# A change to a kernel

A Trainium2 kernel in raw Bass. Each change is traced through the code before it is run; then its result is given, and at the end why.

## The inputs

The reference program's inputs, by name, type and shape:

~~~text
L0_attn_x: float32 [4, 256, 512]
L0_attn_Wq: float32 [512, 512]
L0_attn_Wk: float32 [128, 512]
L0_attn_Wv: float32 [128, 512]
L0_attn_Wo: float32 [512, 512]
L0_ffn_W1: float32 [512, 2048]
L0_ffn_fc1_bias: float32 [2048]
L0_ffn_W2: float32 [2048, 512]
L0_ffn_fc2_bias: float32 [512]
L1_attn_w_qkv: float32 [768, 512]
L1_attn_b_qkv: float32 [768]
L1_attn_w_dense: float32 [512, 512]
L1_attn_b_dense: float32 [512]
L1_ffn_w12: float32 [1024, 512]
L1_ffn_b12: float32 [1024]
L1_ffn_w3: float32 [512, 512]
L1_ffn_b3: float32 [512]
~~~

## The kernel

This version passes the check below. Parts that the changes do not touch are left out, as marked.

~~~python
from contextlib import ExitStack
import numpy as np
import concourse.bass as bass
from concourse import mybir
F32 = mybir.dt.float32
F32R = mybir.dt.float32r
BF16 = mybir.dt.bfloat16
ALU = mybir.AluOpType
ACT = mybir.ActivationFunctionType
AX = mybir.AxisListType
P = 128
B, T, D = 4, 256, 512
HD = 16
NH, NKV = 32, 8
REP = NH // NKV
KT = D // P
QKV = (NH + 2 * NKV) * HD
S = 4
UH = NH // S
TT = T // P
# ... lines 21 to 28 stand in the diff
CHUNKS = (2048 // P, 512 // P)
PIECE = 512
# ... lines 31 to 42 stand in the diff
def slot_of(n):
    return n % RING
def half_tiles(L, h):
# ... lines 46 to 51 stand in the diff
    done, k, upto = 0.0, 0, 0.0
    for slot, w in zip(slots, weights):
        upto += total * w / sum(weights)
        done += sum(map(cost, slot))
        while k < len(fill) and (cost(fill[k]) == 0 or done + cost(fill[k]) / 2 <= upto):
            slot.append(fill[k])
            done += cost(fill[k])
            k += 1
    slots[-1] += fill[k:]
    return slots
def followers(x):
    if x[0] == "xn":
        return [(1, ("drain", x))]
    if x[0] == "qkv" and direct(x):
        return [(1, ("drain", x)), (1, ("store",) + x[1:])]
    if x[0] == "qkv":
        return [(1, ("drain", x)), (2, ("turn", x)), (4, ("round", x)), (4, ("store",) + x[1:])]
# ... lines 69 to 71 left out
    if x[0] == "up" and x[1] == 1:
        c = x[2]
        if x[3] == 0:
# ... lines 75 to 98 stand in the diff
    return [("split", L, what, k) for k in ks]
def start_slots():
    o = [[("stats", 0, 0), ("root", 0, 0), ("rstd", 0, 0), ("ln", 0)] + split(0, "attn", 4, 5)]
# ... lines 102 to 143 stand in the diff
    if u < LU - 1:
        p = u + 1
        fill += parts(("up", 0, 2 * p, 0)) + parts(("up", 0, 2 * p + 1, 0))
    else:
        c, j = divmod(u - (LU - 1), 2)
# ... lines 149 to 205 left out
    slots = start_slots()
# ... lines 207 to 219 left out
    return None
def work_banks(order, wk):
    bank, before, user = {}, {}, {}
# ... lines 223 to 229 stand in the diff
            bank[x], before[x] = k, user.get(k)
# ... lines 231 to 237 stand in the diff
    return bank, before
def direct(x):
    return x[0] == "qkv" and x[1] < B
def emptied_by(step):
    if step[0] in ("m", "mt", "v", "wo") or step[0] == "qkv" and not direct(step):
        return step
    if step[0] == "drain" and (step[1][0] == "xn" or direct(step[1])):
# ... lines 245 to 256 left out
def build(nc, x_in, attn_w, up_w, down_w, up_b, qkv_b, out_b, rope, out):
    order = program_order()
    wk = numbered(order, "m", "mt", "xn", "qkv", "v", "wo", "down")
    em = {x: k for k, x in enumerate(y for y in map(emptied_by, order) if y and y[0] != "up" and (y[0] != "qkv" or direct(y)))}
    cp = numbered(order, "xn", "qkv")
    sp = numbered(order, "split")
    lows = [x[1] for x in order if x[0] == "low"]
# ... lines 264 to 269 stand in the diff
    hips = {x: k for k, x in enumerate(x for x in order if x[0] == "qkv" and x[1] >= B)}
    rounds = {x: k for k, x in enumerate(x[1] for x in order if x[0] == "round")}
    bank_of, before = work_banks(order, wk)
# ... lines 273 to 279 left out
    for x in order:
        if adds_to(x):
            final[adds_to(x)] = x
# ... lines 283 to 290 stand in the diff
        def sem(name):
            return ctx.enter_context(nc.semaphore(name))
        banks = ctx.enter_context(nc.psum_tensor("banks", [P, 8, 512], F32))
# ... lines 294 to 297 left out
        w_up = sb("w_up", [P, 2, 2, PIECE], F32R)
        w_down = sb("w_down", [P, 2, 2, PIECE], F32R)
        hid = sb("hid", [P, HID, 2, 512], F32R)
# ... lines 301 to 313 stand in the diff
        o_div = sb("o_div", [P, T])
        o_t = sb("o_t", [P, T])
        ctxT = sb("ctxT", [P, 2, S, T], F32R)
        qkv_v = sb("qkv_v", [P, 2, T])
# ... lines 318 to 323 left out
        ones = sb("ones", [P, P], F32R)
        ident = sb("ident", [P, P])
        identb = sb("identb", [P, P], BF16)
        mask_qk = sb("mask_qk", [P, P], BF16)
# ... lines 328 to 331 left out
        rs0 = sb("rs0", [P, NT])
        rs1 = sb("rs1", [P, NT])
        rstd = sb("rstd", [P, NT])
# ... lines 335 to 340 stand in the diff
        bias_split = sem("bias_split")
        raw_loaded = [sem(f"raw_loaded{k}") for k in range(RAW)]
        hi_split = sem("hi_split")
# ... lines 344 to 349 left out
        wk_filled = sem("wk_filled")
        wk_copied = sem("wk_copied")
        wk_emptied = sem("wk_emptied")
        staged = [sem(f"staged{k}") for k in range(2)]
        q_loaded = [sem(f"q_loaded{k}") for k in range(RING)]
        k_loaded = [sem(f"k_loaded{k}") for k in range(2)]
        m_loaded = [sem(f"m_loaded{k}") for k in range(RING)]
        st_filled = sem("st_filled")
        exp_done = sem("exp_done")
        mask_done = sem("mask_done")
# ... lines 360 to 371 left out
        up_done = sem("up_done")
        gate_done = sem("gate_done")
        full_done = sem("full_done")
# ... lines 375 to 382 stand in the diff
        def wait_fill_read(eng, x):
            if x[0] == "qkv" and not direct(x):
                eng.wait_ge(wk_copied, cp[x] + 1)
            elif x[0] == "up" and x[1] == 1 and x[3] == 0:
                eng.wait_ge(gate_done, x[2] + 1)
            elif x[0] == "up":
                eng.wait_ge(full_done, hids["hidden", x[1], x[2]] + 1)
            else:
                eng.wait_ge(wk_emptied, em[x] + 1)
        def wait_low_part(eng, x):
            if x in lo_dve:
# ... lines 394 to 399 stand in the diff
            eng.wait_ge(wk_filled, wk[("down",) + c_pair + (HT - 1,)] + 1)
        def chunk_at(k):
            return (0, k) if k < 2 * CHUNKS[0] else (1, k - 2 * CHUNKS[0])
        def stat_tiles(x):
            return range(TT * x[2], TT * x[2] + TT)
        def piece(L, what, k):
            if what == "attn":
                if k < 6:
                    to = [w_qkv[:, h, k // 2, 2 * (k % 2):2 * (k % 2) + 2, :].rearrange("p k n -> p (k n)") for h in range(2)]
                else:
                    to = [w_out[:, h, k - 6, :] for h in range(2)]
                return attn_w[L][:, k * PIECE:(k + 1) * PIECE], to
            if what == "up":
                c, j = (k, 0) if L == 0 else divmod(k, 2)
                slot = k % 2
                return up_w[L][c % CHUNKS[L]][:, j * PIECE:(j + 1) * PIECE], [w_up[:, slot, h, :] for h in range(2)]
            return down_w[L][k % CHUNKS[L]], [w_down[:, k % 2, h, :] for h in range(2)]
        def wait_weights_free(eng, L, what, k):
            if what == "attn" and L == 1:
                x = ("qkv", B - 1, k // 2) if k < 6 else ("wo", B - 1, 1)
                eng.wait_ge(wk_filled, wk[x] + 1)
            if what == "up":
                k += 2 * CHUNKS[0] * L
                if k >= 2:
                    eng.wait_ge(up_done, k - 1)
            if what == "down":
                k += 2 * CHUNKS[0] * L
# ... lines 427 to 433 stand in the diff
            def load_x(b):
                sp_.dma_start(x_res[:, TT * b:TT * b + TT, :],
                              x_in[b].rearrange("(t p) d -> p t d", p=P)).then_inc(x_loaded[b], 16)
            load_x(0)
            sp_.wait_ge(raw_loaded[1], 16)
            load_x(1)
            for dst, src in ((table[:, :, :], rope), (bias_qkv[:, :], qkv_b), (bias_up[:, :], up_b)):
                sp_.dma_start(dst, src).then_inc(c_loaded, 16)
            for x in order:
                if x[0] == "load_bias":
# ... lines 444 to 449 stand in the diff
                    if direct(("qkv", n, pair)):
# ... lines 451 to 490 stand in the diff
                if x[0] == "out":
                    tile = x[1]
                    wait_tile_sum(sp_, final[1, tile])
                    sp_.dma_start(out[tile // TT, (tile % TT) * P:(tile % TT) * P + P, :],
                                  x_res[:, tile, :]).then_inc(out_done, 16)
            sp_.wait_ge(out_done, 16 * NT)
        @block.gpsimd
        def _(pool):
            pieces = [x for x in order if x[0] == "split"]
            def load(k):
                if k >= RAW:
                    wait_low_part(pool, pieces[k - RAW])
                src, _ = piece(*pieces[k][1:])
                pool.dma_start(raw[:, k % RAW, :], src).then_inc(raw_loaded[k % RAW], 16)
            load(0)
            load(1)
            nc.gpsimd.memset(ident[:, :], 0.0).then_inc(made, 1)
            pool.wait_ge(made, 1)
            nc.gpsimd.affine_select(out=ident[:, :], in_=ident[:, :], compare_op=ALU.not_equal, fill=1.0,
                                    base=0, pattern=[[-1, P]], channel_multiplier=1).then_inc(made, 1)
            pool.wait_ge(made, IDENT)
# ... lines 512 to 535 stand in the diff
            done = [(made, ALL_MADE)]
            def in_order():
                pool.wait_ge(*done[0])
            for x in order:
                if x[0] == "low":
                    x = x[1]
                    k = sp[x]
                    if x in lo_pool:
                        _, to = piece(*x[1:])
                        pool.wait_ge(hi_split, k + 1)
                        in_order()
                        nc.gpsimd.tensor_tensor(to[1], raw[:, k % RAW, :], to[0].bitcast(F32),
                                                ALU.subtract).then_inc(lo_split_pool, 1)
                        done[0] = (lo_split_pool, lo_pool[x] + 1)
# ... lines 550 to 562 stand in the diff
                    pool.wait_ge(ctx_hi, u + 1)
                    in_order()
                    nc.gpsimd.tensor_tensor(ctxT[:, 1, s, :], o_t[:, :], ctxT[:, 0, s, :].bitcast(F32),
                                            ALU.subtract).then_inc(ctx_lo, 1)
                    done[0] = (ctx_lo, u + 1)
                if x[0] == "drain" and x[1][0] == "qkv" and not direct(x[1]):
                    x = x[1]
                    _, n, pair = x
# ... lines 571 to 576 left out
                    nc.gpsimd.tensor_tensor(rot_a[:, 0:w, :], qkv_v[:, 0:w, :],
                                            table[:, 0:1, :].to_broadcast([P, w, T]), ALU.mult).then_inc(rot_cos, 1)
                    done[0] = (rot_cos, hips[x] + 1)
                if x[0] == "round":
                    x = x[1]
                    _, n, pair = x
# ... lines 583 to 590 left out
        def _(pe):
            def work(x):
                if before[x]:
                    wait_fill_read(pe, before[x])
                return bank_of[x]
# ... lines 596 to 600 left out
            for step in order:
# ... lines 602 to 608 left out
                if x[0] == "xn":
                    _, n, t = x
                    k = work(x)
                    pe.wait_ge(ln_done, TT * n + t + 1)
                    for c in range(KT):
                        mm = nc.tensor.transpose(banks[:, k, c * P:c * P + P], xn[:, t, c * P:c * P + P], ident[:, :])
                    mm.then_inc(wk_filled, 1)
                if x[0] == "qkv":
                    _, n, pair = x
                    k = work(x) if opens else bank_of[x]
                    if opens:
                        pe.wait_ge(wk_emptied, em[("xn", n, 1)] + 1)
                        wait_low_part(pe, ("split", n // B, "attn", 2 * pair + 1))
                    for j, c in mine([(j, c) for j in range(2) for c in range(KT)]):
                        mm = three(banks[:, k, j * T:j * T + T],
                                   lambda h: w_qkv[:, h, pair, c, j * P:j * P + P], lambda h: xnT[:, slot_of(n), h, c, :],
                                   c == 0, c == KT - 1)
                    if closes:
                        mm.then_inc(wk_filled, 1)
                if x[0] == "v":
                    n = x[1]
                    k = work(x)
                    pe.wait_ge(wk_copied, cp[("qkv", n, 2)] + 1)
                    for t in range(TT):
# ... lines 633 to 693 stand in the diff
                        pe.wait_ge(wk_emptied, em[("v", n)] + 1)
                    for g in range(4):
                        o = banks[32 * g:32 * g + 32, PV_BANK, :]
                        p_ = probs[:, 4 * t + g, :]
# ... lines 698 to 700 left out
                        mm = nc.tensor.matmul(o, v_sb[:, t, 4 * f + g, :], p_, start=t == 0, stop=t == 1,
                                              skip_group_check=True)
                    mm.then_inc(pv_done, 1)
                if x[0] == "wo":
                    _, n, t = x
                    k = work(x) if opens else bank_of[x]
                    pe.wait_ge(ctx_lo, S * n + part + 1)
                    if opens:
                        wait_low_part(pe, ("split", n // B, "attn", 9))
                    for s in mine(range(S)):
                        mm = three(banks[:, k, :], lambda h: ctxT[:, h, s, t * P:t * P + P],
                                   lambda h: w_out[:, h, s, :], s == 0, s == S - 1)
                    if closes:
                        mm.then_inc(wk_filled, 1)
                if x[0] == "up":
                    _, L, c, j = x
                    n0, n1 = sorted((B * L + 2 * (c // CHUNKS[L]), B * L + 2 * (c // CHUNKS[L]) + 1), key=slot_of)
                    a, b_ = slot_of(n0), slot_of(n1)
                    slot = (c + j) % 2 if L == 0 else j
# ... lines 720 to 748 left out
        def _(act):
            for x in order:
                if x[0] == "split":
                    k = sp[x]
                    _, to = piece(*x[1:])
# ... lines 754 to 762 left out
                if x[0] == "xn":
                    _, n, t = x
                    act.wait_ge(wk_filled, wk[x] + 1)
                    if n >= RING and t == 0:
                        m = n - RING
                        act.wait_ge(wk_filled, max(wk[("qkv", m, j)] for j in range(3)) + 1)
                        act.wait_ge(up_done, ups[up_last[m // B, m % B // 2]] + 1)
                    nc.scalar.copy(xnT[:, slot_of(n), 0, :, t * P:t * P + P],
                                   banks[:, bank_of[x], :].rearrange("p (k t) -> p k t", k=KT)).then_inc(wk_copied, 1)
                if x[0] == "qkv":
                    _, n, pair = x
                    k = stg[("store", n, pair)]
                    w = 2 if pair < 2 else 1
                    bank = banks[:, bank_of[x], :].rearrange("p (j t) -> p j t", j=2)
# ... lines 777 to 783 stand in the diff
                        if hips[x]:
                            act.wait_ge(rot_cos, hips[x])
# ... lines 786 to 789 left out
                    if pair == 2:
                        if n > 1:
                            act.wait_ge(wk_filled, wk[("v", n - 2)] + 1)
# ... lines 793 to 797 left out
                if x[0] == "round":
                    x = x[1]
                    _, n, pair = x
# ... lines 801 to 820 stand in the diff
                    n, s, f = unit(u)
                    act.wait_ge(o_back, u + 1)
                    if n and s == 0:
                        act.wait_ge(wk_filled, wk[("wo", n - 1, 1)] + 1)
                    nc.scalar.copy(ctxT[:, 0, s, :], o_t[:, :]).then_inc(ctx_hi, 1)
                if x[0] == "hidden" and x[1] == 0:
                    c = x[2]
                    bank = banks[:, bank_of["up", 0, c, 0], :]
                    act.wait_ge(up_done, ups["up", 0, c, 0] + 1)
# ... lines 830 to 835 left out
                    nc.scalar.activation(hid[:, c % HID, 0, :], bank, ACT.Gelu_apprx_tanh, bias=bias).then_inc(hi_done, 1)
                    nc.scalar.activation(hid_f[:, c % 2, :], bank, ACT.Gelu_apprx_tanh, bias=bias).then_inc(full_done, 1)
# ... lines 838 to 856 left out
        def _(dve):
# ... lines 858 to 862 left out
            for x in order:
# ... lines 864 to 931 left out
                if x[0] == "turn":
# ... lines 933 to 936 left out
                    nc.vector.tensor_tensor(rot_b[:, 0:w, :], rot_b[:, 0:w, :], rot_a[:, 0:w, :],
                                            ALU.add).then_inc(rot_done, 1)
                if x[0] == "bias":
                    nc.vector.tensor_copy(identb[:, :], ident[:, :]).then_inc(identb_made, 1)
# ... lines 941 to 944 left out
                if x[0] == "v":
                    n = x[1]
                    dve.wait_ge(wk_filled, wk[x] + 1)
                    if n == 0:
                        dve.wait_ge(made, ONES_V)
                    if n:
                        dve.wait_ge(pv_done, 2 * S * n)
                    nc.vector.tensor_copy(v_sb[:, :, :, 0:HD],
# ... lines 953 to 973 stand in the diff
                    if k == 0:
                        dve.wait_ge(pv_done, 2 * u + 2)
                        if u:
                            dve.wait_ge(o_divided, u)
                        nc.vector.transpose(o_tok[:, :], banks[:, PV_BANK, :]).then_inc(o_turned, 1)
                    by = o_tok[:, :].rearrange("p (r q c) -> p r q c", r=2, q=8)
                    if k == 1:
                        dve.wait_ge(o_turned, u + 1)
                        nc.vector.reciprocal(o_rec[:, :].rearrange("p (r q) -> p r q", r=2), by[:, :, :, HD]).then_inc(o_inverted, 1)
# ... lines 983 to 1002 left out
                if x[0] == "hidden" and x[1] == 1:
                    _, L, c = x
                    k = hids[x]
                    dve.wait_ge(gate_done, c + 1)
                    dve.wait_ge(up_done, ups[("up", 1, c, 1)] + 1)
# ... lines 1008 to 1010 left out
                    nc.vector.scalar_tensor_tensor(out=hid_f[:, 1, :], in0=banks[:, bank_of["up", 1, c, 1], :],
                                                   scalar=bias_up[:, cc:cc + 1], in1=hid_f[:, 0, :],
                                                   op0=ALU.add, op1=ALU.mult).then_inc(full_done, 1)
                if x[0] == "hidden_lo":
                    _, L, c = x
# ... lines 1016 to 1020 left out
                        wait_pair_used(dve, (m_, c_ // 2))
                    nc.vector.tensor_tensor(hid[:, c % HID, 1, :], hid_f[:, c % 2 if L == 0 else 1, :], hid[:, c % HID, 0, :].bitcast(F32),
# ... lines 1023 to 1032 stand in the diff
        return w.T.reshape(KT, P, -1).transpose(1, 0, 2)
    block = (REP + 2) * HD
    w0 = np.concatenate([i["L0_attn_Wq"][q_rows(lambda h: h * HD)], i["L0_attn_Wk"][kd(lambda g: g * HD)],
                         i["L0_attn_Wv"][gd(lambda g: g * HD)]])
# ... lines 1037 to 1046 left out
    down1 = i["L1_ffn_w3"].T.reshape(CHUNKS[1], P, D)
    up_b = np.concatenate([i["L0_ffn_fc1_bias"].reshape(-1, P), i["L1_ffn_b12"].reshape(-1, P)]).T
    zero = np.zeros(D, np.float32)
    out_b = np.stack([np.stack([i["L0_ffn_fc2_bias"], i["L1_ffn_b3"]]), np.stack([zero, i["L1_attn_b_dense"]])])
# ... lines 1051 to 1057 stand in the diff
            "down0": c(down0), "down1": c(down1), "up_b": c(up_b), "qkv_b": c(i["L1_attn_b_qkv"][rows1].reshape(-1, P).T),
            "out_b": c(out_b), "rope": c(rope)}
def kernel(**inputs):
# ... lines 1061 to 1070 left out
~~~

## The check

Each version is built for the chip and then run in the instruction-level simulator with its race detector on. The run must end, and the outputs must be finite and agree with the reference within bounds. A version can fail by a data race, a semaphore race, a deadlock, NaN or inf, wrong values, a read of memory that it has not written, or a refusal by the build. The simulator fills memory that was never written with NaN and refuses most reads of bytes that still belong to an earlier tile.

## Change 1, to the kernel above

~~~diff
--- before.py
+++ after.py
@@ -21,8 +21,11 @@
 NT = B * TT
 LU = B * S
 UNITS = 2 * LU
-ROWS = 96
-MROW = 96
+HALF = 64
+ROWS = 48
+MROW = 48
+SOON = -1
+STEPS = 4
 EPS = 1e-5
 SCALES = (1.0 / 4.0, 1.0 / 16.0)
 MASKED = -1e38
@@ -31,12 +34,15 @@
 RAW = 4
 RING = 3
 ST_BANKS = (0, 1)
-WORK_BANKS = (2, 3, 4, 5, 7)
+MAX_BANKS = (2, 3)
+WORK_BANKS = (4, 5, 7)
 PV_BANK = 6
 HID = 4
 HT = 4
-COST = {"up": 681, "down": 681, "wo": 693, "qkv": 363, "xn": 440, "v": 220, "st": 233, "m": 250, "mt": 110, "pv": 995}
+COST = {"up": 681, "down": 681, "wo": 693, "qkv": 363, "xn": 440, "v": 220, "st": 330, "m": 240, "mt": 110, "pv": 995}
 def halves(x):
+    if x[0] == "m":
+        return 1 if x[1] < LU else 2
     return {"up": 4, "down": 2, "wo": 4, "qkv": 8}.get(x[0], 1)
 def parts(x):
     return [("part", x, p) for p in range(halves(x) - 1)] + [x]
@@ -46,6 +52,8 @@
     ns = sorted((B * L + 2 * h, B * L + 2 * h + 1), key=slot_of)
     return [TT * (n % B) + t for n in ns for t in range(TT)]
 def cost(x):
+    if x[0] == "part" and x[1][0] == "m":
+        return 300
     return COST.get((x[1] if x[0] == "part" else x)[0], 0)
 def spread(slots, fill, weights):
     total = sum(map(cost, fill)) + sum(cost(x) for slot in slots for x in slot)
@@ -75,24 +83,29 @@
             return [(0, ("gate", c))]
         return [(0, ("hidden", 1, c)), (2, ("hidden_hi", 1, c)), (3, ("hidden_lo", 1, c))]
     if x[0] == "down":
-        return [(1, ("add",) + x[1:])]
+        return [(SOON, ("add",) + x[1:])]
     if x[0] == "split":
         return [(1, ("low", x))]
     return []
 def with_followers(slots):
     due = [[] for _ in range(len(slots) + 5)]
-    o = []
+    soon, o = [], []
     for g, slot in enumerate(slots):
-        head = [k for k, x in enumerate(slot) if x[0] in ("st", "m")]
+        head = [k for k, x in enumerate(slot) if x[0] in ("st", "m", "pv")]
         cut = head[-1] + 1 if head else 0
         for x in slot[:cut] + due[g] + slot[cut:]:
             o.append(x)
+            if cost(x):
+                o += soon
+                soon = []
             for d, y in followers(x):
                 if d == 0:
                     o.append(y)
+                elif d == SOON:
+                    soon.append(y)
                 else:
                     due[g + d].append(y)
-    for left in due[len(slots):]:
+    for left in due[len(slots):] + [soon]:
         o += left
     return o
 def split(L, what, *ks):
@@ -102,42 +115,40 @@
     o += [[("xn", 0, 0), ("xn", 0, 1)] + split(0, "attn", 0, 1)]
     o += [[("stats", 0, 1), ("root", 0, 1), ("rstd", 0, 1), ("ln", 1)]]
     o += [parts(("qkv", 0, 2)) + split(0, "attn", 2, 3)]
-    o += [parts(("qkv", 0, 0)) + [("load_k", 0, 0), ("load_k", 0, 1)]]
+    o += [parts(("qkv", 0, 0)) + [("load_k", 0)]]
     o += [[("xn", 1, 0), ("xn", 1, 1), ("load_q", 0), ("load_q", 1)] + split(0, "up", 0, 1)]
     o += [parts(("qkv", 0, 1)) + [("v", 0)]]
     o += [parts(("up", 0, 0, 0)) + [("load_q", 2), ("load_bias",)]]
-    ms = spread([[("m", 0, i)] for i in range(8)], parts(("qkv", 1, 2)), [1] * 8)
+    ms = spread([[("m", 0, j)] for j in range(STEPS)], parts(("qkv", 1, 2)), [1] * STEPS)
     later = parts(("up", 0, 1, 0)) + parts(("qkv", 1, 0)) + [("bias",)]
-    ms += spread([[("m", 1, i)] for i in range(4)], later, [1] * 4)
-    ms[8] += [("mt", 0), ("mrow", 0)]
-    ms[9] += split(0, "up", 2, 3)
-    ms[10] += split(0, "down", 0, 1)
+    ms += spread([[("m", 1, 0)], [("m", 1, 1)], [], []], later, [1] * 4)
+    ms[4] += [("mt", 0), ("mrow", 0)]
+    ms[5] += split(0, "up", 2, 3)
+    ms[6] += split(0, "down", 0, 1)
     return o + ms
 def unit_slots(u):
     L, v = divmod(u, LU)
     n, s = divmod(u, S)
     b = n - B * L
-    slots = [[("st", u, i)] for i in range(8)]
-    for i in range(8):
-        if i < 4 and u + 1 < UNITS:
-            slots[i].append(("m", u + 1, i + 4))
-        if i >= 4 and u + 2 < UNITS:
-            slots[i].append(("m", u + 2, i - 4))
+    slots = [[] for _ in range(8)]
+    for j in range(STEPS):
+        w, i = (u + 1, j + 2) if j < 2 else (u + 2, j - 2)
+        maxima = parts(("m", w, i)) if w < UNITS else []
+        slots[2 * j] += maxima[:-1] + [("st", u, j)] + maxima[-1:]
+    if u > 0:
+        slots[0].append(("pv", u - 1, 1))
+    slots[4].append(("pv", u, 0))
     if s == 2 and n + 1 < 2 * B:
-        slots[0].append(("load_k", n + 1, 0))
-    if s == 0 and n > 0:
-        slots[0].append(("load_k", n, 1))
+        slots[0].append(("load_k", n + 1))
     if 0 < u < UNITS - 2:
         slots[0].append(("load_q", u + 2))
     if u > 0:
-        slots[1].append(("pv", u - 1, 1))
-        slots[2].append(("norm", u - 1, 0))
-        slots[3] += [("norm", u - 1, 1), ("norm", u - 1, 2)]
-        slots[4].append(("norm", u - 1, 3))
-        slots[5].append(("ctx", u - 1))
+        slots[1].append(("norm", u - 1, 0))
+        slots[2] += [("norm", u - 1, 1), ("norm", u - 1, 2)]
+        slots[3].append(("norm", u - 1, 3))
+        slots[4].append(("ctx", u - 1))
     if u + 1 < UNITS:
-        slots[5] += [("mt", u + 1), ("mrow", u + 1)]
-    slots[5].append(("pv", u, 0))
+        slots[4] += [("mt", u + 1), ("mrow", u + 1)]
     if s == 0 and n > 0:
         slots[2].append(("v", n))
     fill = []
@@ -223,7 +234,10 @@
     taken, recent = set(), list(WORK_BANKS)
     for step in order:
         x = step[1] if step[0] == "part" else step
-        if (x in wk or x[0] == "up") and x not in bank:
+        if x[0] == "m":
+            bank[x], before[x] = MAX_BANKS, user.get(MAX_BANKS)
+            user[MAX_BANKS] = x
+        elif (x in wk or x[0] == "up") and x not in bank:
             k = [k for k in recent if k not in taken][0]
             recent.remove(k)
             recent.append(k)
@@ -231,7 +245,7 @@
             user[k] = x
             taken.add(k)
         y = emptied_by(step)
-        if y:
+        if y and y[0] != "m":
             taken.remove(bank[y])
             recent.remove(bank[y])
             recent.append(bank[y])
@@ -264,6 +278,7 @@
     lo_dve = {x: k for k, x in enumerate(x for x in lows if low_on_dve(x))}
     lo_pool = {x: k for k, x in enumerate(x for x in lows if not low_on_dve(x))}
     stg = numbered(order, "store")
+    stores = [2 if x[2] < 2 else 1 for x in order if x[0] == "store"]
     stt = numbered(order, "stats")
     ups = numbered(order, "up")
     hids = numbered(order, "hidden")
@@ -283,8 +298,8 @@
     up_last = {}
     for x in ups:
         up_last[x[1], x[2] // CHUNKS[x[1]]] = x
-    qscr = nc.dram_tensor("q_parts", (2 * B, S, 2 * HD, UH * T), F32, kind="Internal").ap()
-    kscr = nc.dram_tensor("k_parts", (2 * B, 4, HD, NKV * T), F32, kind="Internal").ap()
+    qscr = nc.dram_tensor("q_parts", (2 * B, S, 2, P, T), F32, kind="Internal").ap()
+    kscr = nc.dram_tensor("k_parts", (2 * B, 2, P, T), F32, kind="Internal").ap()
     with ExitStack() as ctx:
         def sb(name, shape, dt=F32):
             return ctx.enter_context(nc.sbuf_tensor(name, shape, dt))
@@ -301,13 +316,13 @@
         hid_f = sb("hid_f", [P, 2, 512])
         xn = sb("xn", [P, TT, D])
         xnT = sb("xnT", [P, RING, 2, KT, T], F32R)
-        q_sb = sb("q_sb", [P, RING, UH, T], F32R)
-        k_sb = sb("k_sb", [P, NKV, T], F32R)
+        q_sb = sb("q_sb", [P, RING, UH // 2, T], F32R)
+        k_sb = sb("k_sb", [P, 2, NKV // 2, T], F32R)
         v_t = sb("v_t", [P, 2, T])
         v_sb = sb("v_sb", [P, TT, NKV, 2 * HD])
         stage = sb("stage", [P, 2, 2, 2, T], F32R)
         probs = sb("probs", [P, 8, 512])
-        neg_max = sb("neg_max", [P, S, UH, TT])
+        neg_max = sb("neg_max", [P, S, 2, 2, 2, TT])
         max_t = sb("max_t", [TT * UH, 2, P], F32R)
         o_tok = sb("o_tok", [P, 2 * T])
         o_rec = sb("o_rec", [P, 16])
@@ -335,6 +350,7 @@
         bias_raw = probs[:, 6:8, :]
         x_loaded = [sem(f"x_loaded{b}") for b in range(B)]
         bias_loaded = sem("bias_loaded")
+        ones_loaded = sem("ones_loaded")
         c_loaded = sem("c_loaded")
         made = sem("made")
         identb_made = sem("identb_made")
@@ -375,8 +391,8 @@
         hi_done = sem("hi_done")
         lo_done = sem("lo_done")
         out_done = sem("out_done")
-        def st_index(u, i):
-            return 8 * u + i
+        def st_index(u, j):
+            return STEPS * u + j
         def unit(u):
             n, s = divmod(u, S)
             return n, s, s // 2
@@ -394,6 +410,8 @@
                 eng.wait_ge(lo_split_dve, lo_dve[x] + 1)
             else:
                 eng.wait_ge(lo_split_pool, lo_pool[x] + 1)
+        def wait_stored(eng, k):
+            eng.wait_ge(staged[k % 2], 16 * sum(stores[i] for i in range(k % 2, k + 1, 2)))
         def wait_tile_sum(eng, x):
             eng.wait_ge(wk_emptied, em[x if x[0] == "wo" else ("down",) + x[1:]] + 1)
         def wait_pair_used(eng, c_pair):
@@ -427,7 +445,7 @@
                 if k >= 2:
                     L0, c0 = chunk_at(k - 2)
                     wait_pair_used(eng, (L0, c0 // 2))
-        IDENT, Q_ZERO, ONES_V, ZEROED, ALL_MADE, EARLY = 2, 7, 8, 9, 12, 9
+        IDENT, ONES_V, ZEROED, ONES, ALL_MADE, EARLY = 2, 3, 4, 5, 7, 9
         block = ctx.enter_context(nc.Block())
         @block.sync
         def _(sp_):
@@ -444,6 +462,10 @@
                     sp_.wait_ge(made, ZEROED)
                     for row in (0, 32):
                         sp_.dma_start(bias_raw[row:row + 2, :, :], out_b).then_inc(bias_loaded, 16)
+                    sp_.wait_ge(made, ONES)
+                    for row in (MROW, HALF + MROW):
+                        sp_.dma_start(k_sb[row:row + 1, :, :, :].rearrange("o a c t -> o (a c t)").bitcast(F32),
+                                      ones[0:2 * NKV // 2 * T // P, :].bitcast(F32)).then_inc(ones_loaded, 16)
                 if x[0] == "store":
                     _, n, pair = x
                     k = stg[x]
@@ -451,40 +473,41 @@
                         sp_.wait_ge(wk_emptied, em[("qkv", n, pair)] + 1)
                     else:
                         sp_.wait_ge(staged_lo, rounds[("qkv", n, pair)] + 1)
-                    if pair < 2:
-                        for j in range(2):
-                            dst = qscr[n, 2 * pair + j].rearrange("(h d) (g t) -> (d g) h t", h=2, g=UH)
-                            sp_.dma_start(dst, stage[:, k % 2, :, j, :].bitcast(F32)).then_inc(staged[k % 2], 16)
-                    else:
-                        for j in range(2):
-                            dst = kscr[n].rearrange("(h e) d (g t) -> e (d g) h t", e=2, g=NKV)[j]
-                            sp_.dma_start(dst, stage[:, k % 2, :, 0, :].bitcast(F32)).then_inc(staged[k % 2], 16)
+                    for j in range(2 if pair < 2 else 1):
+                        dst = qscr[n, 2 * pair + j] if pair < 2 else kscr[n]
+                        sp_.dma_start(dst.rearrange("h q t -> q h t"),
+                                      stage[:, k % 2, :, j, :].bitcast(F32)).then_inc(staged[k % 2], 16)
                 if x[0] == "load_q":
                     u = x[1]
                     n, s, f = unit(u)
                     k = stg[("store", n, f)]
-                    sp_.wait_ge(staged[k % 2], 32 * (k // 2 + 1))
+                    wait_stored(sp_, k)
                     if u >= RING:
-                        sp_.wait_ge(st_filled, st_index(u - RING, 7) + 1)
-                    for e in range(2):
-                        sp_.dma_start(q_sb[32 * e:32 * e + 32, u % RING, :, :].rearrange("p g t -> p (g t)").bitcast(F32),
-                                      qscr[n, s]).then_inc(q_loaded[u % RING], 16)
+                        sp_.wait_ge(st_filled, st_index(u - RING, STEPS - 1) + 1)
+                    rows = qscr[n, s].rearrange("h (e a d c) t -> a (h e) d (c t)", e=2, a=2, c=4)
+                    for a in range(2):
+                        to = q_sb[HALF * a:HALF * a + ROWS, u % RING, :, :].rearrange("p c t -> p (c t)").bitcast(F32)
+                        sp_.dma_start(to[0:2 * HD], rows[a]).then_inc(q_loaded[u % RING], 16)
+                        sp_.dma_start(to[2 * HD:], rows[a, 0:2]).then_inc(q_loaded[u % RING], 16)
                 if x[0] == "load_k":
-                    _, n, f = x
-                    k = stg[("store", n, 2)]
-                    sp_.wait_ge(staged[k % 2], 32 * (k // 2 + 1))
-                    if n:
-                        sp_.wait_ge(st_filled, st_index(S * (n - 1) + 2 * f + 1, 7) + 1)
-                    g = slice(4 * f * T, (4 * f + 4) * T)
-                    sp_.dma_start(k_sb[0:4 * HD, 4 * f:4 * f + 4, :].rearrange("p g t -> p (g t)").bitcast(F32),
-                                  kscr[n].rearrange("q d x -> (q d) x")[:, g]).then_inc(k_loaded[f], 16)
+                    n = x[1]
+                    wait_stored(sp_, stg[("store", n, 2)])
+                    if n > 1:
+                        sp_.wait_ge(st_filled, st_index(S * (n - 1) - 1, STEPS - 1) + 1)
+                    rows = kscr[n].rearrange("h (e a d c) t -> a (h e) d (c t)", e=2, a=2, c=4)
+                    for a in range(2):
+                        to = k_sb[HALF * a:HALF * a + ROWS, n % 2, :, :].rearrange("p c t -> p (c t)").bitcast(F32)
+                        sp_.dma_start(to[0:HD], rows[a, 0:2]).then_inc(k_loaded[n % 2], 16)
+                        sp_.dma_start(to[HD:], rows[a]).then_inc(k_loaded[n % 2], 16)
                 if x[0] == "mrow":
                     u = x[1]
                     sp_.wait_ge(wk_emptied, em[("mt", u)] + 1)
                     if u >= RING:
-                        sp_.wait_ge(st_filled, st_index(u - RING, 7) + 1)
-                    sp_.dma_start(q_sb[MROW:MROW + 1, u % RING, :, :].rearrange("o h t -> o (h t)").bitcast(F32),
-                                  max_t[:, u % 2, :].bitcast(F32)).then_inc(m_loaded[u % RING], 16)
+                        sp_.wait_ge(st_filled, st_index(u - RING, STEPS - 1) + 1)
+                    for a in range(2):
+                        row = HALF * a + MROW
+                        sp_.dma_start(q_sb[row:row + 1, u % RING, :, :].rearrange("o c t -> o (c t)").bitcast(F32),
+                                      max_t[8 * a:8 * a + 8, u % 2, :].bitcast(F32)).then_inc(m_loaded[u % RING], 16)
                     if u == 0:
                         load_x(2)
                         load_x(3)
@@ -512,24 +535,16 @@
             pool.wait_ge(x_loaded[0], 16)
             load(2)
             load(3)
-            nc.gpsimd.memset(k_sb[64:ROWS, :, :].bitcast(F32), 0.0).then_inc(made, 1)
-            pool.wait_ge(made, 3)
-            load(4)
-            load(5)
-            nc.gpsimd.memset(k_sb[MROW:MROW + 1, :, :].bitcast(F32), 1.0).then_inc(made, 1)
-            pool.wait_ge(made, 4)
-            for k in range(RING):
-                load(6 + k)
-                nc.gpsimd.memset(q_sb[64:ROWS, k, :, :].bitcast(F32), 0.0).then_inc(made, 1)
-                pool.wait_ge(made, 5 + k)
+            for k in range(4, EARLY):
+                load(k)
             nc.gpsimd.memset(v_sb[:, :, :, :], 1.0).then_inc(made, 1)
             pool.wait_ge(made, ONES_V)
             nc.gpsimd.memset(bias_raw[:, :, :], 0.0).then_inc(made, 1)
             pool.wait_ge(made, ZEROED)
             nc.gpsimd.memset(ones[:, :].bitcast(F32), 1.0).then_inc(made, 1)
-            pool.wait_ge(made, 10)
+            pool.wait_ge(made, ONES)
             nc.gpsimd.memset(mask_qk[:, :], 0.0).then_inc(made, 1)
-            pool.wait_ge(made, 11)
+            pool.wait_ge(made, ONES + 1)
             nc.gpsimd.affine_select(out=mask_qk[:, :], in_=mask_qk[:, :], compare_op=ALU.is_ge, fill=MASKED,
                                     base=0, pattern=[[-1, P]], channel_multiplier=1).then_inc(made, 1)
             pool.wait_ge(made, ALL_MADE)
@@ -550,13 +565,14 @@
                     if EARLY <= k + RAW < len(pieces):
                         load(k + RAW)
                 if x[0] == "st" and x[1] >= LU:
-                    _, u, i = x
-                    tri = probs[:, i, 0:512 if i < 4 else 2 * P].rearrange("p (r t) -> p r t", r=2)[:, :, 0:P]
-                    pool.wait_ge(exp_done, st_index(u, i) + 1)
+                    _, u, j = x
+                    t = j // 2
+                    tri = probs[:, 2 * j:2 * j + 2, 0:2 * P if t else 512].rearrange("p a (r t) -> p a r t", r=2)[:, :, :, 0:P]
+                    pool.wait_ge(exp_done, st_index(u, j) + 1)
                     in_order()
                     nc.gpsimd.affine_select(out=tri, in_=tri, compare_op=ALU.is_ge, fill=0.0, base=0,
-                                            pattern=[[0, 2], [1, P]], channel_multiplier=-1).then_inc(mask_done, 1)
-                    done[0] = (mask_done, st_index(u - LU, i) + 1)
+                                            pattern=[[0, 2], [0, 2], [1, P]], channel_multiplier=-1).then_inc(mask_done, 1)
+                    done[0] = (mask_done, st_index(u - LU, j) + 1)
                 if x[0] == "ctx":
                     u = x[1]
                     n, s, f = unit(u)
@@ -633,61 +649,62 @@
                         mm = nc.tensor.transpose(banks[:, k, t * P:t * P + P], v_t[:, n % 2, t * P:t * P + P], ident[:, :])
                     mm.then_inc(wk_filled, 1)
                 if x[0] == "m":
-                    _, u, i = x
+                    _, u, j = x
                     n, s, f = unit(u)
-                    t, g = divmod(i, 4)
-                    k = work(x)
-                    if x == ("m", 0, 0):
-                        pe.wait_ge(made, Q_ZERO)
-                    if x == ("m", LU, 0):
-                        pe.wait_ge(identb_made, 1)
-                    if i == 0:
-                        pe.wait_ge(q_loaded[u % RING], 32 * (u // RING + 1))
-                        pe.wait_ge(k_loaded[f], 16 * (n + 1))
-                    w = T if n < B or t == 1 else P
-                    for r in range(2):
-                        mm = nc.tensor.matmul(banks[:, k, r * T:r * T + w],
-                                              q_sb[0:ROWS, u % RING, 2 * g + r, t * P:t * P + P], k_sb[0:ROWS, 4 * f + g, 0:w],
-                                              start=r == 0, stop=n < B and r == 1, skip_group_check=True)
-                    if n >= B:
-                        diagonal = banks[:, k, :].rearrange("p (r t) -> p r t", r=2)[:, :, t * P:t * P + P]
-                        mm = nc.tensor.matmul(diagonal, identb[:, :], mask_qk[:, None, :].to_broadcast([P, 2, P]),
-                                              start=False, stop=True, skip_group_check=True)
-                    mm.then_inc(wk_filled, 1)
+                    t, pair = divmod(j, 2)
+                    ks = work(x) if opens else bank_of[x]
+                    if opens and not closes:
+                        if x == ("m", LU, 0):
+                            pe.wait_ge(identb_made, 1)
+                        for k in ks:
+                            diagonal = banks[:, k, :].rearrange("p (r t) -> p r t", r=2)[:, :, t * P:t * P + P]
+                            nc.tensor.matmul(diagonal, identb[:, :], mask_qk[:, None, :].to_broadcast([P, 2, P]),
+                                             start=True, stop=False, skip_group_check=True)
+                    if closes:
+                        if j == 0:
+                            pe.wait_ge(q_loaded[u % RING], 64 * (u // RING + 1))
+                            pe.wait_ge(k_loaded[n % 2], 64 * (n // 2 + 1))
+                        w = T if n < B or t == 1 else P
+                        for r in range(2):
+                            for a in range(2):
+                                rows = slice(HALF * a, HALF * a + ROWS)
+                                mm = nc.tensor.matmul(banks[:, ks[a], r * T:r * T + w],
+                                                      q_sb[rows, u % RING, 2 * pair + r, t * P:t * P + P],
+                                                      k_sb[rows, n % 2, 2 * f + pair, 0:w],
+                                                      start=opens and r == 0, stop=r == 1, skip_group_check=True)
+                        mm.then_inc(wk_filled, 1)
                 if x[0] == "mt":
                     u = x[1]
                     n, s, f = unit(u)
                     k = work(x)
-                    pe.wait_ge(wk_emptied, em[("m", u, 7)] + 1)
-                    nc.tensor.transpose(banks[0:TT * UH, k, 0:P], neg_max[:, s, :, :].rearrange("p h t -> p (h t)"),
+                    pe.wait_ge(wk_emptied, em[("m", u, STEPS - 1)] + 1)
+                    nc.tensor.transpose(banks[0:TT * UH, k, 0:P], neg_max[:, s].rearrange("p a b r t -> p (a b r t)"),
                                         ident[:, :]).then_inc(wk_filled, 1)
                 if x[0] == "st":
-                    _, u, i = x
+                    _, u, j = x
                     n, s, f = unit(u)
-                    t, g = divmod(i, 4)
-                    k = st_index(u, i)
-                    bank_k = ST_BANKS[k % 2]
-                    if k >= 2:
-                        pe.wait_ge(exp_done, k - 1)
-                    if k == 0:
-                        pe.wait_ge(made, ALL_MADE)
-                    if i == 0:
-                        pe.wait_ge(m_loaded[u % RING], 16 * (u // RING + 1))
-                    keys = k_sb[0:MROW + 1, 4 * f + g, t * P:t * P + P]
-                    bank = banks[:, bank_k, :].rearrange("p (r t) -> p r t", r=2)
-                    if n < B or t == 0:
-                        mm = nc.tensor.matmul(bank, keys, q_sb[0:MROW + 1, u % RING, 2 * g:2 * g + 2, :], start=True, stop=True)
+                    t, pair = divmod(j, 2)
+                    k = st_index(u, j)
+                    if k:
+                        pe.wait_ge(exp_done, k)
                     else:
-                        later = banks[:, bank_k, 0:2 * P].rearrange("p (r t) -> p r t", r=2)
-                        mm = nc.tensor.matmul(later, keys, q_sb[0:MROW + 1, u % RING, 2 * g:2 * g + 2, P:], start=True, stop=True)
+                        pe.wait_ge(ones_loaded, 32)
+                    if j == 0:
+                        pe.wait_ge(m_loaded[u % RING], 32 * (u // RING + 1))
+                    q0 = 0 if n < B or t == 0 else P
+                    for a in range(2):
+                        rows = slice(HALF * a, HALF * a + MROW + 1)
+                        mm = nc.tensor.matmul(banks[:, ST_BANKS[a], 0:2 * (T - q0)].rearrange("p (r t) -> p r t", r=2),
+                                              k_sb[rows, n % 2, 2 * f + pair, t * P:t * P + P],
+                                              q_sb[rows, u % RING, 2 * pair:2 * pair + 2, q0:], start=True, stop=True)
                     mm.then_inc(st_filled, 1)
                 if x[0] == "pv":
                     _, u, t = x
                     n, s, f = unit(u)
                     if n < B:
-                        pe.wait_ge(exp_done, st_index(u, 4 * t + 3) + 1)
+                        pe.wait_ge(exp_done, st_index(u, 2 * t + 1) + 1)
                     else:
-                        pe.wait_ge(mask_done, st_index(u - LU, 4 * t + 3) + 1)
+                        pe.wait_ge(mask_done, st_index(u - LU, 2 * t + 1) + 1)
                     if t == 0 and u:
                         pe.wait_ge(o_turned, u)
                     if t == 0 and s == 0:
@@ -777,7 +794,7 @@
                     act.wait_ge(wk_filled, wk[x] + 1)
                     if n < B:
                         if k >= 2:
-                            act.wait_ge(staged[k % 2], 32 * (k // 2))
+                            wait_stored(act, k - 2)
                         ins = nc.scalar.copy(stage[:, k % 2, 0, 0:w, :], bank[:, 0:w, :])
                     else:
                         act.wait_ge(c_loaded, 48)
@@ -801,20 +818,20 @@
                     k = stg[("store", n, pair)]
                     w = 2 if pair < 2 else 1
                     act.wait_ge(rot_done, hips[x] + 1)
-                    act.wait_ge(staged[k % 2], 32 * (k // 2))
+                    wait_stored(act, k - 2)
                     nc.scalar.copy(stage[:, k % 2, 0, 0:w, :], rot_b[:, 0:w, :]).then_inc(rot_hi, 1)
                 if x[0] == "st":
-                    _, u, i = x
+                    _, u, j = x
                     n, s, f = unit(u)
-                    t = i // 4
-                    k = st_index(u, i)
+                    t = j // 2
+                    k = st_index(u, j)
                     act.wait_ge(st_filled, k + 1)
-                    if k == 6:
+                    if k == 3:
                         act.wait_ge(bias_split, 1)
                     if u:
                         act.wait_ge(pv_done, 2 * (u - 1) + t + 1)
                     w = 2 * P if n >= B and t == 1 else 512
-                    nc.scalar.activation(probs[:, i, 0:w], banks[:, ST_BANKS[k % 2], 0:w], ACT.Exp,
+                    nc.scalar.activation(probs[:, 2 * j:2 * j + 2, 0:w], banks[:, 0:2, 0:w], ACT.Exp,
                                          scale=SCALES[n // B]).then_inc(exp_done, 1)
                 if x[0] == "ctx":
                     u = x[1]
@@ -953,21 +970,21 @@
                                           banks[:, bank_of[x], 0:TT * P].rearrange("p (t g d) -> p t g d", t=TT, g=NKV)
                                           ).then_inc(wk_emptied, 1)
                 if x[0] == "m":
-                    _, u, i = x
+                    _, u, j = x
                     n, s, f = unit(u)
-                    t, g = divmod(i, 4)
+                    t, pair = divmod(j, 2)
                     dve.wait_ge(wk_filled, wk[x] + 1)
                     if n:
                         dve.wait_ge(wk_filled, wk[("mt", u - S)] + 1)
                     w = T if n < B or t == 1 else P
-                    nc.vector.tensor_reduce(neg_max[:, s, 2 * g:2 * g + 2, t],
-                                            banks[:, bank_of[x], :].rearrange("p (r t) -> p r t", r=2)[:, :, 0:w],
+                    nc.vector.tensor_reduce(neg_max[:, s, :, pair, :, t],
+                                            banks[:, MAX_BANKS[0]:MAX_BANKS[1] + 1, :].rearrange("p a (r t) -> p a r t", r=2)[:, :, :, 0:w],
                                             AX.X, ALU.max, negate=True).then_inc(wk_emptied, 1)
                 if x[0] == "mt":
                     u = x[1]
                     dve.wait_ge(wk_filled, wk[x] + 1)
                     if u >= 2:
-                        dve.wait_ge(m_loaded[(u - 2) % RING], 16 * ((u - 2) // RING + 1))
+                        dve.wait_ge(m_loaded[(u - 2) % RING], 32 * ((u - 2) // RING + 1))
                     nc.vector.tensor_copy(max_t[:, u % 2, :], banks[0:TT * UH, bank_of[x], 0:P]).then_inc(wk_emptied, 1)
                 if x[0] == "norm":
                     _, u, k = x
@@ -1023,10 +1040,11 @@
                                             ALU.subtract).then_inc(lo_done, 1)
 _PERM_HEAD = [[4 * (4 * (s // 2) + g) + 2 * (s % 2) + r for g in range(4) for r in range(2)] for s in range(S)]
 def _layouts(i):
+    rows = [(8 * e + d, a, c) for e in range(2) for a in range(2) for d in range(8) for c in range(4)]
     def q_rows(head_row):
-        return np.array([head_row(_PERM_HEAD[s][h]) + d for s in range(S) for d in range(HD) for h in range(UH)])
+        return np.array([head_row(_PERM_HEAD[s][2 * (2 * (c // 2) + a) + c % 2]) + d for s in range(S) for d, a, c in rows])
     def kd(base):
-        return np.array([base(g) + d for d in range(HD) for g in range(NKV)])
+        return np.array([base(2 * c + a) + d for d, a, c in rows])
     def gd(base):
         return np.array([base(g) + d for g in range(NKV) for d in range(HD)])
     def by_part(w):
@@ -1051,7 +1069,7 @@
     inv = (np.float32(1.0) / np.power(np.float32(1e6), np.arange(0, HD, 2, dtype=np.float32) / np.float32(HD))).astype(np.float32)
     ang = np.outer(inv, np.arange(T, dtype=np.float32)).astype(np.float32)
     cos, sin = np.cos(ang), np.sin(ang)
-    row = np.arange(P) // 8
+    row = np.array([d for d, _, _ in rows])
     rope = np.stack([cos[row % 8], np.where((row < 8)[:, None], sin[row % 8], -sin[row % 8])], 1).astype(np.float32)
     c = np.ascontiguousarray
     return {"x": c(i["L0_attn_x"]), "attn0": c(attn[0]), "attn1": c(attn[1]), "up0": c(up0), "up1": c(up1),
~~~

### Trace

1. The hunks, in order.
   - Constants: HALF=64, ROWS=MROW=48, SOON, STEPS=4.
   - Banks: MAX_BANKS=(2,3), WORK_BANKS=(4,5,7). `halves` returns 1 or 2 for "m", and `cost` returns 300 for an "m" part.
   - `followers`: the "add" follower becomes SOON, which `with_followers` now handles.
   - `start_slots` and `unit_slots`: four "m" and four "st" per unit instead of eight, with parts for "m"; "load_k" has one index.
   - `work_banks`: a separate branch for "m".
   - DRAM `qscr`, `kscr`; SBUF `q_sb`, `k_sb`, `neg_max`; new semaphore `ones_loaded`; helper `wait_stored`.
   - Sync: loads of ones, store, load_q, load_k, mrow with new counts (64, 64, 32).
   - Pool: memsets of `k_sb` and `q_sb` removed, `made` renumbered, mask on pairs of slots.
   - PE: "m", "mt", "st" and "pv" rewritten. ACT: exp reads two banks. DVE: the reduce reads two banks.
   - Host: row permutation and rope rows.

2. Rows of the operands. The host order is p = 64e + 32a + 4d + c. `"h (e a d c) t -> a (h e) d (c t)"` merges h (stride 128T) with e (stride 64T, count 2), so the merge is regular. `to[0:2*HD]` gets hi then lo and `to[2*HD:]` gets hi again, so q rows are hi, lo, hi. `k_sb` takes hi in 0:16, then hi, lo. The products are hi·hi, lo·hi, hi·lo over 48 rows. Row 48 holds the maximum in q and ones in k. The ones source has 2*8//2*256//128 = 16 rows of 128, or 2048 values, matching 2·4·256. The numbers agree.

3. Are the removed memsets still needed? "m" reads rows 0:48 and 64:112, all of them written by load_q and load_k. "st" reads one row more, written by mrow and by the ones DMA. The first "st" waits `ones_loaded` 32 (two DMAs of 16). No unwritten row is read.

4. Counts. load_q makes four DMAs, and PE waits 64·(u//3+1). load_k makes four, and PE waits 64·(n//2+1). mrow makes two, and both PE and DVE wait 32 per use. `wait_stored` sums `stores` over the same parity, two DMAs for q pairs and one for pair 2, which equals the DMAs issued. These meet.

5. Reuse of buffers. `k_sb[..., n % 2]` is overwritten for n>1 after `st_index(S*(n-1)-1, 3)+1`, which is the last unit of n-2. `q_sb` slot u%3 waits for the last "st" of u-3. `max_t` slot u%2 waits for mrow of u-2. "st" waits `exp_done >= k`, so banks 0 and 1 are empty before refill. Each wait covers the reader.

6. `wait_ge(made, ALL_MADE)` at the first "st" went away, so is `mask_qk` finished before the first masked matmul? Pool reaches the first ctx only after `done = [(made, ALL_MADE)]`, and PE waits `ctx_lo` at "wo" of n=0, long before unit 16. This is ordered.

7. a=0 writes bank ks[0] and a=1 writes bank ks[1], so these two row tiles never share a bank in "m" or "st". The Trainium skill's PSUM page names different row tiles in one bank × quadrant as the collision, and separate banks avoid it.

8. Accumulation with the mask first. In layer 1 the part issues the diagonal matmul with `start=True`, and the closing step issues `start=opens and r == 0`, which is False. Per the PSUM page, the first flag clears the bits of the whole bank, so columns off the diagonal are overwritten and the diagonal columns add. With t=0, w=128 covers the masked columns; with t=1, w=256 covers them. The values are right if the instructions get to run.

9. Operands of the reduce and of exp: [P,2,2,w] reduced to [P,2,2], and [P,2,w] copied through Exp. Both are PSUM reads by DVE or ACT, which may read PSUM. Flattened "(a b r t)" gives rows 8a+4b+2r+t, matching `max_t[8*a:8*a+8]` laid out as c=2b+r, then t. No conflict.

10. `work_banks`, layer 0. Each ("m", u, j) occurs once, since `halves` gives 1 for x[1] < 16. ("m",0,0) has before None; ("m",0,1) has before ("m",0,0), and so on. PE waits `wk_emptied >= em[previous]+1`, which DVE raises after its reduce. Does this serve as the guard of banks 2 and 3? Yes, for this layer.

11. `work_banks`, layer 1. At u=14, j=2 gives w=16, i=0. `parts(("m",16,0))` is [("part", x, 0), x] with x=("m",16,0), because `halves` is 2. Is x handled once or twice by the loop? The line `x = step[1] if step[0] == "part" else step` yields the same x for both steps, and the new branch is `if x[0] == "m":` without the `x not in bank` that the elif retains.
   - First visit (part): before[x] = ("m",15,3), the previous user; then user[MAX_BANKS] = x.
   - Second visit (closing step): before[x] = user.get(MAX_BANKS) = x. The first value is lost.
   So before[("m",16,0)] is ("m",16,0) itself, and the same holds for every "m" of units 16 to 31.

12. What PE does with it. `ks = work(x) if opens else bank_of[x]` runs `wait_fill_read(pe, before[x])`. An "m" is neither qkv nor up, so the line is `eng.wait_ge(wk_emptied, em[x] + 1)`. With e = em[x], PE needs e+1 before the first matmul of x. The increment numbered e is the one after DVE's reduce for x itself, since `em` enumerates emptied steps in program order and `emptied_by` returns the closing "m".

13. Can e+1 arrive otherwise? DVE takes "m" with `dve.wait_ge(wk_filled, wk[x] + 1)` first, and that increment is `mm.then_inc(wk_filled, 1)` under `if closes`, later on the stopped PE stream. The DVE stream follows `order`, so it stands at x; everything numbered below e gives a total of e at most. The lines defining `opens` and `closes` are left out, but the opening step must be one of x's two steps, and both precede or are the fill. PE and DVE wait on each other.

14. Does anything earlier stop the kernel? Layer 0, steps 2 to 10, shows ordered loads, filled rows and met counts. Only the start of unit 16's maxima, during unit 14, meets the self-wait. The bank release lines skip "m" (`y[0] != "m"`), so the three remaining work banks rotate as before.

15. Weighing. The layout, masks and counts hold on the printed lines. The fault of steps 11 to 13 is certain on every schedule: PE waits for the emptying of a bank pair that it has not filled. The forecast is a deadlock when PE opens ("m",16,0).

Verdict before the run: it deadlocks (chance of passing: 3 in 100).

### Result

The version deadlocked.

~~~text
DeadlockException: Deadlock detected!
simulate(): machine quiescent with 5 timeline(s) still parked — deadlock:
  Core 0: DVE waits for PE, PE waits for DVE.
  Core 0: DVE is stuck at I-7690 (EventSemaphore, just before kernel.py:980): wk_filled (Sem121) is 170 and must be >= 171. PE I-3558 (Matmult, kernel.py:671) would add 1, but comes 9 instructions after I-3547, where PE is stuck; 133 more instructions would add to it.
  Core 0: PE is stuck at I-3547 (EventSemaphore, just before kernel.py:661): wk_emptied (Sem123) is 168 and must be >= 169. DVE I-7691 (TensorReduce, kernel.py:980) would add 1, but comes 1 instruction after I-7690, where DVE is stuck; 123 more instructions would add to it.
  Core 0: SP is stuck at I-288 (EventSemaphore, just before kernel.py:509): wk_emptied (Sem123) is 168 and must be >= 170. DVE I-7691 (TensorReduce, kernel.py:980) would add 1, but comes 1 instruction after I-7690, where DVE is stuck; 123 more instructions would add to it.
  Core 0: PL is stuck at I-815 (EventSemaphore, just before kernel.py:581): ctx_hi (Sem142) is 13 and must be >= 14. ACT I-6187 (TensorCopy, kernel.py:842) would add 1, but comes 3 instructions after I-6184, where ACT is stuck; 18 more instructions would add to it.
  Core 0: ACT is stuck at I-6184 (EventSemaphore, just before kernel.py:834): st_filled (Sem134) is 58 and must be >= 59. PE I-3552 (Matmult, kernel.py:697) would add 1, but comes 4 instructions after I-3547, where PE is stuck; 69 more instructions would add to it.
~~~

## Trying a fix

Step 11 found it. PE's `wk_emptied` 168 of 169 is the self-wait of ("m", 16, 0); DVE's I-7691 would raise it but stands behind `wk_filled` 170 of 171, which PE owes. The "m" branch needs the `x not in bank` test that the `elif` has.

~~~diff
--- before.py
+++ after.py
@@ -235,5 +235,5 @@
     for step in order:
         x = step[1] if step[0] == "part" else step
-        if x[0] == "m":
+        if x[0] == "m" and x not in bank:
             bank[x], before[x] = MAX_BANKS, user.get(MAX_BANKS)
             user[MAX_BANKS] = x
~~~

The closing step now fails both tests, since `x` is in `bank`, so `before[("m", 16, 0)]` stays ("m", 15, 3), whose reduce needs nothing from the new fill. No semaphore count or buffer changes. The remaining risk is layer 1, which the deadlock hid: the mask issued first, the paired `affine_select` and the left-out lines that set `opens` and `closes`. The printed lines agree there, so a pass is likely. Chance of passing: 88 in 100.

The patched version passed the check.

The run confirms that the one-line guard ends the deadlock and that the layer-1 maxima, masks and counts which the deadlock hid pass the check; the patched version was not run on a chip. It cures the fault: the wait now names the previous user of banks 2 and 3, so it still guards the refill. The increments and buffers stay as they were, but the count that PE waits for before each layer-1 "m" does change: it falls from that of the "m" itself to that of the one before. No overlap and no part of the change is given up, and the printed lines show no other place to mend.

## Why change 1 failed

The deciding rule comes from the code: a bank's previous user must be recorded once per tile, at its first step. Before the change two things protected these lines: an "m" came as a single step, since `halves` gave it 1, and it was placed by the branch that tests `x not in bank`. The change dropped both for layer 1.

A chip would hang as well (not run), since the emitted instructions hold the cycle of waits.

The trace in hindsight. The forecast was right. Step 11 decided it, by running the new branch for both steps of ("m", 16, 0), and steps 12 and 13 turned it into the cycle of PE and DVE. Step 13 assumed how `opens` and `closes` fall, whose lines are left out; the message settles it, since the Matmult that would add to `wk_filled` comes after PE's wait.

To carry over. When bookkeeping that records a buffer's previous user gets a new branch, or its items are split into more steps, check it against items that the order lists more than once: a second visit without the "already placed" guard can make the item its own predecessor.
